# A change to a kernel

A Trainium2 kernel in Tile for eight cores. Each change is traced through the code before it is run; then its result is given, and at the end why.

## The inputs

From the reference program:

~~~python
kernel_name = 'mk_seq_postln_d2_jaxref_r4_6b682e'
~~~

The reference program's inputs, by name, type and shape, before any split over the cores:

~~~text
L0_attn_x: bfloat16 [8, 1024, 256]
L0_attn_qkv_weight: bfloat16 [768, 256]
L0_attn_proj_weight: bfloat16 [256, 256]
L0_attn_proj_bias: bfloat16 [256]
L0_ffn_router_w: bfloat16 [8, 256]
L0_ffn_router_b: bfloat16 [8]
L0_ffn_experts_inter: bfloat16 [7, 256, 1024]
L0_ffn_experts_out: bfloat16 [7, 1024, 256]
L1_attn_W_q: bfloat16 [256, 256]
L1_attn_W_k: bfloat16 [256, 256]
L1_attn_W_v: bfloat16 [256, 256]
L1_attn_b_q: bfloat16 [256]
L1_attn_b_k: bfloat16 [256]
L1_attn_b_v: bfloat16 [256]
L1_ffn_gate: bfloat16 [8, 256]
L1_ffn_corr_bias: bfloat16 [8]
L1_ffn_w1: bfloat16 [8, 128, 128]
L1_ffn_w2: bfloat16 [8, 128, 128]
L1_ffn_fc1_w: bfloat16 [128, 256]
L1_ffn_fc2_w: bfloat16 [256, 128]
L1_ffn_up_w: bfloat16 [1024, 256]
L1_ffn_down_w: bfloat16 [256, 1024]
~~~

## The kernel

This version passes the check below.

~~~python
from contextlib import ExitStack
import numpy as np
import ml_dtypes
import concourse.bass as bass
from concourse import mybir
from concourse.kernels.custom_comms.mesh import tile_mesh_allgather_device, tile_mesh_alltoall_device
from concourse.replica_groups import get_cc_xor_peer_info
GROUPS = [list(range(8))]
F = mybir.ActivationFunctionType
A = mybir.AluOpType
X = mybir.AxisListType.X
F32, BF, F16 = mybir.dt.float32, mybir.dt.bfloat16, mybir.dt.float16
U32 = mybir.dt.uint32
E = mybir.EngineType
CH = ((0, 1), (1, 1), (2, 2), (4, 2), (6, 1), (7, 1))
S = 160
NS = 7 * S
NK = (NS + 127) // 128
CAP = 1024.0
def input_shard_spec():
    return {}
def _consts():
    eye = np.eye(128)
    tri = np.triu(np.ones((128, 128)), 1)
    ones = np.ones((128, 128))
    blk = np.kron(np.eye(16), np.ones((8, 8)))
    blk16 = np.kron(np.eye(16), np.ones((8, 1)))
    iota = np.tile(np.arange(S)[None, :], (128, 1))
    slot = np.full((128, NK), -5.0)
    for k in range(NK):
        for p in range(128):
            s = k * 128 + p
            if s < NS:
                slot[p, k] = s % S
    i8 = np.tile(np.arange(8)[None, :], (128, 1))
    c16 = np.concatenate([eye, tri, ones, iota], 1).astype(np.float16)
    cb = np.concatenate([eye, ones], 1).astype(ml_dtypes.bfloat16)
    c32 = np.concatenate([blk, blk16, slot, i8, np.full((128, 1), 1e-5), np.full((128, 1), 1e-15 / 1024), np.ones((128, 1))], 1).astype(np.float32)
    lt = (np.arange(8)[None, :] < np.arange(8)[:, None]).astype(np.float32)
    return c16, cb, c32, lt
def kernel(tc, ins, outs):
    nc = tc.nc
    c16n, cbn, c32n, ltn = _consts()
    c16d, cbd, c32d, ltd = (nc.inline_tensor(a, name=n) for a, n in ((c16n, "k16"), (cbn, "kbf"), (c32n, "k32"), (ltn, "klt")))
    out = outs[0]
    with (
        tc.sbuf_pool(name="sb", bufs=1) as sb,
        tc.sbuf_pool(name="wk", bufs=2) as wk,
        ExitStack() as late,
        tc.tile_pool(name="dr", bufs=1, space=bass.MemoryType.DRAM) as dr,
        tc.manual_schedule(engines={E.SP}),
        ExitStack() as man,
    ):
        moe, att, psA = ExitStack(), ExitStack(), ExitStack()
        mp = moe.enter_context(tc.sbuf_pool(name="mp", bufs=1))
        x1p = moe.enter_context(tc.sbuf_pool(name="x1p", bufs=1))
        ap = att.enter_context(tc.sbuf_pool(name="ap", bufs=1))
        ps = [psA.enter_context(tc.psum_pool(name="psA", bufs=1))]
        nmm = [8]
        def mm512():
            return ps[0].tile([128, 512], F32, name="mm", bufs=nmm[0])
        def tr16(dt):
            return mm512()[:].bitcast(dt)
        cnt = [0]
        def ev(eng, o, i, func=F.Copy):
            if eng == "a":
                nc.scalar.activation(o, i, func)
            elif func == F.Relu:
                nc.vector.tensor_scalar(o, i, 0.0, None, op0=A.max)
            else:
                nc.vector.tensor_copy(o, i)
        def evac(o, i, func=F.Copy):
            cnt[0] += 1
            ev("a" if cnt[0] % 2 else "v", o, i, func)
        c16 = sb.tile([128, c16n.shape[1]], F16, name="c16")
        cb = sb.tile([128, cbn.shape[1]], BF, name="cb")
        c32 = sb.tile([128, c32n.shape[1]], F32, name="c32")
        lt = sb.tile([128, 8], F32, name="lt")
        eye16, tri16, ones16, iota16 = (c16[:, a:b] for a, b in ((0, 128), (128, 256), (256, 384), (384, 384 + S)))
        eyeb, onesb = cb[:, 0:128], cb[:, 128:256]
        blk, blk16, slotc, i8c = (c32[:, a:b] for a, b in ((0, 128), (128, 144), (144, 144 + NK), (144 + NK, 152 + NK)))
        epsc = c32[:, 152 + NK : 153 + NK]
        epsd = c32[:, 153 + NK : 154 + NK]
        onec = c32[:, 154 + NK : 155 + NK]
        x = ins["L0_attn_x"]
        qkvw = ap.tile([128, 6, 256], BF, name="qkvw")
        qsrc = ins["L0_attn_qkv_weight"].rearrange("(a p) c -> p a c", p=128)
        nc.scalar.dma_start(out=qkvw[:, 2:6], in_=qsrc[:, 2:6])
        nc.sync.dma_start(out=cb[:], in_=cbd[:, :])
        nc.scalar.preload_act_table_set("natural_log_exp_and_others")
        pid = nc.sync.partition_id()
        xb = ap.tile([128, 8, 256], BF, name="xb")
        xsrc = x[bass.ds(pid, 1)].rearrange("o (p t) c -> p (o t) c", t=8)
        for h in range(2):
            nc.sync.dma_start(out=xb[:, 4 * h : 4 * h + 4], in_=xsrc[:, 4 * h : 4 * h + 4])
        xi = sb.tile([128, 8, 256], BF, name="xi")
        xis = x.rearrange("b (j r) c -> j r b c", r=8)[:, bass.ds(pid, 1)].rearrange("j o b c -> j (o b) c")
        nc.scalar.dma_start(out=qkvw[:, 0:2], in_=qsrc[:, 0:2])
        for h in range(2):
            nc.sync.dma_start(out=xi[:, 4 * h : 4 * h + 4], in_=xis[:, 4 * h : 4 * h + 4])
        nc.sync.dma_start(out=c32[:], in_=c32d[:, :])
        nc.sync.dma_start(out=c16[:], in_=c16d[:, :])
        nc.sync.dma_start(out=lt[:], in_=ltd[bass.ds(pid, 1), :].to_broadcast([128, 8]))
        def load(name, shape, src, pool=None):
            t = (pool or sb).tile(shape, BF, name=name)
            nc.sync.dma_start(out=t[:], in_=src[:] if not isinstance(src, bass.AP) else src)
            return t
        projw = load("projw", [128, 2, 256], ins["L0_attn_proj_weight"].rearrange("(a p) c -> p a c", p=128))
        pb = load("pb", [1, 256], ins["L0_attn_proj_bias"].rearrange("(o c) -> o c", o=1))
        rw = load("rw", [8, 256], ins["L0_ffn_router_w"])
        rb = load("rb", [1, 8], ins["L0_ffn_router_b"].rearrange("(o c) -> o c", o=1))
        wi, wo = [], []
        def load_expert(e):
            wi.append(load(f"wi{e}", [128, 2, 1024], ins["L0_ffn_experts_inter"][e].rearrange("(a p) i -> p a i", p=128), mp))
            wo.append(load(f"wo{e}", [128, 8, 256], ins["L0_ffn_experts_out"][e].rearrange("(a p) c -> p a c", p=128), mp))
        load_expert(0)
        def transposes(dst3, blocks, ident, dt, eng=None):
            P = blocks[0].shape[0]
            t = tr16(dt)
            v = t[:, 0 : len(blocks) * P].rearrange("p (n q) -> p n q", q=P)
            for n, b in enumerate(blocks):
                nc.tensor.transpose(v[:, n, :], b, ident)
            (evac if eng is None else (lambda o, i: ev(eng, o, i)))(dst3, v)
        wqkvT = ap.tile([128, 2, 6, 128], BF, name="wqkvT")
        xbT = ap.tile([128, 2, 8, 128], BF, name="xbT")
        xiT = ap.tile([128, 2, 8, 128], BF, name="xiT")
        for c in range(2):
            transposes(wqkvT[:, c, 2:6], [qkvw[:, a, c * 128 : c * 128 + 128] for a in range(2, 6)], eyeb, BF)
        kk = ap.tile([128, 8, 256], BF, name="kk")
        vv = ap.tile([128, 8, 2, 130], BF, name="vv")
        nc.gpsimd.memset(vv[:, :, :, 128:130], 1.0)
        for h in range(2):
            for c in range(2):
                transposes(xbT[:, c, 4 * h : 4 * h + 4], [xb[:, t, c * 128 : c * 128 + 128] for t in range(4 * h, 4 * h + 4)], eyeb, BF)
        vkp = [mm512() for i in range(2)]
        def vk_acc(t):
            for i in range(2):
                nc.tensor.matmul(vkp[i][:, 0:129], lhsT=kk[:, t, i * 128 : i * 128 + 128], rhs=vv[:, t, i, 0:129], start=(t == 0), stop=(t == 7))
        for t in range(8):
            p = mm512()
            for c in range(2):
                nc.tensor.matmul(p[:], lhsT=xbT[:, c, t], rhs=wqkvT[:, c, 2:6].rearrange("p a q -> p (a q)"), start=(c == 0), stop=(c == 1))
            ev("av"[t % 2], kk[:, t], p[:, 0:256], F.Relu)
            ev("av"[t % 2], vv[:, t, :, 0:128], p[:, 256:512].rearrange("p (i q) -> p i q", i=2), F.Relu)
            if t > 1:
                vk_acc(t - 2)
        vk_acc(6)
        vk_acc(7)
        pay = ap.tile([128, 2, 9], F32, name="pay")
        for i in range(2):
            vm = wk.tile([128, 128], F32, name="vm")
            nc.vector.scalar_tensor_tensor(vm[:], vkp[i][:, 0:128], 1.0 / 1024, blk, op0=A.mult, op1=A.mult)
            nc.vector.reduce_sum(pay[:, i, 0:8], vm[:].rearrange("p (h e) -> p e h", e=8), axis=X)
            nc.vector.tensor_scalar(pay[:, i, 8:9], vkp[i][:, 128:129], 1.0 / 1024, None, op0=A.mult)
        vka = ap.tile([128, 16, 9], F32, name="vka")
        tile_mesh_allgather_device(tc, vka[:].rearrange("p (r i) f -> p r (i f)", r=8), pay[:].rearrange("p i f -> p (i f)"), "R p f -> S p R f", replica_groups=GROUPS)
        hold = sb.tile([1, 8], F32, name="hold")
        nc.sync.dma_start(out=hold[:], in_=vka[0:1, 0, 0:8])
        wq = load("wq", [128, 2, 256], ins["L1_attn_W_q"].rearrange("(a p) c -> p a c", p=128))
        wk_ = load("wk_", [128, 2, 256], ins["L1_attn_W_k"].rearrange("(a p) c -> p a c", p=128))
        wv = load("wv", [128, 2, 256], ins["L1_attn_W_v"].rearrange("(a p) c -> p a c", p=128))
        bq = load("bq", [128, 2], ins["L1_attn_b_q"].rearrange("(a p) -> p a", p=128))
        gate = load("gate", [8, 256], ins["L1_ffn_gate"])
        up = load("up", [128, 8, 256], ins["L1_ffn_up_w"].rearrange("(a p) c -> p a c", p=128))
        fc1 = load("fc1", [128, 256], ins["L1_ffn_fc1_w"])
        fc2 = load("fc2", [128, 2, 128], ins["L1_ffn_fc2_w"].rearrange("(a p) l -> p a l", p=128))
        w1 = load("w1", [128, 8, 128], ins["L1_ffn_w1"].rearrange("e i l -> i e l"))
        load_expert(1)
        w2 = load("w2", [128, 8, 128], ins["L1_ffn_w2"].rearrange("e l i -> l e i"))
        down = load("down", [128, 2, 1024], ins["L1_ffn_down_w"].rearrange("(a p) s -> p a s", p=128))
        for e in range(2, 4):
            load_expert(e)
        bv = load("bv", [128, 256], ins["L1_attn_b_v"].rearrange("(o c) -> o c", o=1).to_broadcast([128, 256]))
        cbias = load("cbias", [128, 8], ins["L1_ffn_corr_bias"].rearrange("(o c) -> o c", o=1).to_broadcast([128, 8]))
        for c in range(2):
            transposes(wqkvT[:, c, 0:2], [qkvw[:, a, c * 128 : c * 128 + 128] for a in range(2)], eyeb, BF)
        qT = ap.tile([128, 2, 8, 128], BF, name="qT")
        for h in range(2):
            for c in range(2):
                transposes(xiT[:, c, 4 * h : 4 * h + 4], [xi[:, t, c * 128 : c * 128 + 128] for t in range(4 * h, 4 * h + 4)], eyeb, BF, "a")
        for h in range(2):
            for i in range(2):
                p = mm512()
                for c in range(2):
                    nc.tensor.matmul(p[:], lhsT=wqkvT[:, c, i], rhs=xiT[:, c, 4 * h : 4 * h + 4].rearrange("p a q -> p (a q)"), start=(c == 0), stop=(c == 1))
                ev("a", qT[:, i, 4 * h : 4 * h + 4].rearrange("p a q -> p (a q)"), p[:], F.Relu)
        projT = sb.tile([128, 2, 2, 128], BF, name="projT")
        for c in range(2):
            transposes(projT[:, c], [projw[:, a, c * 128 : c * 128 + 128] for a in range(2)], eyeb, BF, "a")
        rwT = sb.tile([128, 2, 8], BF, name="rwT")
        transposes(rwT[:], [rw[:, c * 128 : c * 128 + 128] for c in range(2)], eyeb[0:8, 0:8], BF, "a")
        vkx = ap.tile([128, 16, 144], F16, name="vkx")
        blk_h = blk16.unsqueeze(1).to_broadcast([128, 16, 16])
        nc.gpsimd.tensor_tensor(vkx[:, :, 128:144], blk_h, vka[:, :, 8:9].to_broadcast([128, 16, 16]), op=A.mult)
        for h in range(4):
            r = slice(4 * h, 4 * h + 4)
            nc.vector.tensor_tensor(
                vkx[:, r, 0:128].rearrange("p r (h e) -> p r h e", e=8),
                vka[:, r, 0:8].unsqueeze(2).to_broadcast([128, 4, 16, 8]),
                blk16.unsqueeze(1).unsqueeze(3).to_broadcast([128, 4, 16, 8]),
                op=A.mult,
            )
        def ln_stats(src, mv):
            st = wk.tile([128, 6], F32, name="st", bufs=4)
            nc.vector.bn_stats(st[:], src)
            nc.vector.bn_aggr(mv, st[:])
        def ln_rstd(mv, n):
            l = wk.tile([128, 8], F32, name="lnl", bufs=4)
            nc.scalar.activation(l[:, 0:n], mv[:, :, 1], F.Ln, bias=epsc)
            nc.scalar.activation(mv[:, :, 1], l[:, 0:n], F.Exp, scale=-0.5)
        def ln_mul(mv):
            nc.vector.scalar_tensor_tensor(mv[:, :, 0], mv[:, :, 0], -1.0, mv[:, :, 1], op0=A.mult, op1=A.mult)
        def ln_fin(mv, n, mid=None):
            ln_rstd(mv, n)
            if mid is not None:
                mid()
            ln_mul(mv)
        def ln_apply(eng, dst, src, mv):
            if eng == "a":
                nc.scalar.activation(dst, src, F.Identity, bias=mv[:, 0:1], scale=mv[:, 1:2])
            else:
                nc.vector.tensor_scalar(dst, src, mv[:, 1:2], mv[:, 0:1], op0=A.mult, op1=A.add)
        pi = ap.tile([128, 8, 256], F16, name="pi")
        rec = ap.tile([128, 8, 32], F32, name="rec")
        lnd = ap.tile([128, 8, 32], F32, name="lnd")
        x1 = sb.tile([128, 8, 256], F16, name="x1")
        piT = ap.tile([128, 2, 8, 128], F16, name="piT")
        mv1 = sb.tile([128, 8, 2], F32, name="mv1")
        x1T = x1p.tile([128, 2, 8, 128], F16, name="x1T")
        lg = sb.tile([128, 8, 8], F32, name="lg")
        v8 = sb.tile([128, 8, 8], F32, name="v8")
        ix8 = sb.tile([128, 8, 8], U32, name="ix8")
        pps = {}
        def l0_a(g):
            ps_ = []
            for b in (2 * g, 2 * g + 1):
                p = mm512()
                for i in range(2):
                    nc.tensor.matmul(p[:, i * 144 : i * 144 + 144], lhsT=qT[:, i, b], rhs=vkx[:, 2 * b + i], start=True, stop=True)
                ps_.append((b, p[:, 0:288].rearrange("p (i n) -> p i n", i=2)))
            for b, pv in ps_:
                nc.scalar.activation(lnd[:, b].rearrange("p (i n) -> p i n", i=2), pv[:, :, 128:144], F.Ln, bias=epsd)
            nc.scalar.activation(rec[:, 2 * g : 2 * g + 2], lnd[:, 2 * g : 2 * g + 2], F.Exp, scale=-1.0)
            for b, pv in ps_:
                nc.vector.tensor_tensor(
                    pi[:, b].rearrange("p (i h e) -> p i h e", i=2, e=8),
                    pv[:, :, 0:128].rearrange("p i (h e) -> p i h e", e=8),
                    rec[:, b].rearrange("p (i h) -> p i h", i=2).unsqueeze(3).to_broadcast([128, 2, 16, 8]),
                    op=A.mult,
                )
        def pair_T(dst, src, g, eng):
            t = tr16(F16)
            v = t[:, 0:512].rearrange("p (c b q) -> p c b q", c=2, b=2)
            for b in range(2):
                for c in range(2):
                    nc.tensor.transpose(v[:, c, b], src[:, 2 * g + b, c * 128 : c * 128 + 128], eye16)
            ev(eng, dst[:, :, 2 * g : 2 * g + 2], v)
        def l0_c(g):
            pps[g] = []
            for b in (2 * g, 2 * g + 1):
                p = mm512()
                for c in range(2):
                    nc.tensor.matmul(p[:, 0:256], lhsT=piT[:, c, b], rhs=projT[:, c].rearrange("p a q -> p (a q)"), start=(c == 0), stop=False)
                nc.tensor.matmul(p[:, 0:256], lhsT=onesb[0:1, :], rhs=pb[:], start=False, stop=False)
                nc.tensor.matmul(p[:, 0:256], lhsT=eyeb, rhs=xi[:, b], start=False, stop=True)
                pps[g].append((b, p))
            sts = [wk.tile([128, 6], F32, name="st", bufs=4) for k in range(2)]
            for st, (b, p) in zip(sts, pps[g]):
                nc.vector.bn_stats(st[:], p[:, 0:256])
            for st, (b, p) in zip(sts, pps[g]):
                nc.vector.bn_aggr(mv1[:, b], st[:])
            ln_rstd(mv1[:, 2 * g : 2 * g + 2], 2)
        def l0_d(g):
            ln_mul(mv1[:, 2 * g : 2 * g + 2])
            for b, p in pps[g]:
                ln_apply("a", x1[:, b], p[:, 0:256], mv1[:, b])
        def l0_f(g):
            p = mm512()
            for k in range(2):
                b = 2 * g + k
                for c in range(2):
                    nc.tensor.matmul(p[:, k * 8 : k * 8 + 8], lhsT=x1T[:, c, b], rhs=rwT[:, c], start=(c == 0), stop=False)
                nc.tensor.matmul(p[:, k * 8 : k * 8 + 8], lhsT=onesb[0:1, :], rhs=rb[:], start=False, stop=True)
            nc.vector.tensor_copy(lg[:, 2 * g : 2 * g + 2].rearrange("p a b -> p (a b)"), p[:, 0:16])
            for b in (2 * g, 2 * g + 1):
                nc.vector.max(v8[:, b], lg[:, b])
            for b in (2 * g, 2 * g + 1):
                nc.vector.max_index(ix8[:, b], v8[:, b], lg[:, b])
        man.enter_context(tc.manual_schedule(engines={E.PE, E.Activation, E.DVE}))
        wqT = sb.tile([128, 2, 2, 128], BF, name="wqT")
        wkT = sb.tile([128, 2, 2, 128], BF, name="wkT")
        def prep_qk():
            for c in range(2):
                transposes(wqT[:, c], [wq[:, a, c * 128 : c * 128 + 128] for a in range(2)], eyeb, BF, "a")
                transposes(wkT[:, c], [wk_[:, a, c * 128 : c * 128 + 128] for a in range(2)], eyeb, BF, "a")
        M = sb.tile([128, 2, 256], F16, name="M")
        u = sb.tile([128, 2], F32, name="u")
        def prep_M():
            for a in range(2):
                p = mm512()
                for c in range(2):
                    nc.tensor.matmul(p[:, 0:256], lhsT=wqT[:, c, a], rhs=wkT[:, c].rearrange("p a q -> p (a q)"), start=(c == 0), stop=(c == 1))
                nc.scalar.activation(M[:, a], p[:, 0:256], F.Copy, scale=1.0 / 16)
                p = mm512()
                for c in range(2):
                    nc.tensor.matmul(p[:, 0:1], lhsT=wkT[:, c, a], rhs=bq[:, c : c + 1], start=(c == 0), stop=(c == 1))
                nc.scalar.activation(u[:, a : a + 1], p[:, 0:1], F.Copy, scale=1.0 / 16)
        gateT = sb.tile([128, 2, 8], BF, name="gateT")
        w1T = sb.tile([128, 8, 128], BF, name="w1T")
        w2T = sb.tile([128, 8, 128], BF, name="w2T")
        fc1T = sb.tile([128, 2, 128], BF, name="fc1T")
        fc2T = sb.tile([128, 2, 128], BF, name="fc2T")
        upT = sb.tile([128, 2, 8, 128], BF, name="upT")
        downT = sb.tile([128, 8, 2, 128], BF, name="downT")
        fills = [
            prep_qk,
            lambda: transposes(gateT[:], [gate[:, c * 128 : c * 128 + 128] for c in range(2)], eyeb[0:8, 0:8], BF, "a"),
            lambda: transposes(fc1T[:], [fc1[:, c * 128 : c * 128 + 128] for c in range(2)], eyeb, BF, "a"),
            lambda: transposes(fc2T[:], [fc2[:, a] for a in range(2)], eyeb, BF, "a"),
            lambda: transposes(upT[:, 0], [up[:, a, 0:128] for a in range(8)], eyeb, BF, "a"),
            lambda: transposes(upT[:, 1], [up[:, a, 128:256] for a in range(8)], eyeb, BF, "a"),
            lambda: transposes(w1T[:], [w1[:, e] for e in range(8)], eyeb, BF, "a"),
            lambda: transposes(w2T[:], [w2[:, e] for e in range(8)], eyeb, BF, "a"),
            lambda: transposes(downT[:, 0:4].rearrange("p k a q -> p (k a) q"), [down[:, a, k * 128 : k * 128 + 128] for k in range(4) for a in range(2)], eyeb, BF, "a"),
            lambda: transposes(downT[:, 4:8].rearrange("p k a q -> p (k a) q"), [down[:, a, k * 128 : k * 128 + 128] for k in range(4, 8) for a in range(2)], eyeb, BF, "a"),
        ]
        def fill(n=1):
            for f in fills[:n]:
                f()
            del fills[:n]
        stages = dict(
            A=l0_a,
            B=lambda g: pair_T(piT, pi, g, "a"),
            C=l0_c,
            D=l0_d,
            E=lambda g: pair_T(x1T, x1, g, "v"),
            F=l0_f,
            W=lambda g: fill(),
        )
        for step in "A0 A1 A2 B0 A3 B1 C0 B2 C1 D0 B3 C2 E0 D1 C3 F0 E1 D2 F1 E2 D3 F2 E3 F3".split():
            stages[step[0]](int(step[1]))
        att.close()
        gp = moe.enter_context(tc.sbuf_pool(name="gp", bufs=1, reuse_waits="tile"))
        B88 = [128, 8, 8]
        sh = sb.tile(B88, F32, name="sh")
        nc.vector.tensor_tensor(sh[:], lg[:], v8[:, :, 0:1].to_broadcast(B88), op=A.subtract)
        ex = sb.tile(B88, F32, name="ex")
        nc.scalar.activation(ex[:], sh[:], F.Exp)
        fill(6)
        i8b = i8c.unsqueeze(1).to_broadcast(B88)
        m0 = sb.tile(B88, F32, name="m0")
        nc.vector.tensor_tensor(m0[:], i8b, ix8[:, :, 0:1].to_broadcast(B88), op=A.is_equal)
        m1 = sb.tile(B88, F32, name="m1")
        nc.vector.tensor_tensor(m1[:], i8b, ix8[:, :, 1:2].to_broadcast(B88), op=A.is_equal)
        nc.vector.tensor_tensor(m0[:], m0[:], m1[:], op=A.add)
        nc.vector.tensor_tensor(m0[:], m0[:], ex[:], op=A.mult)
        mk = sb.tile(B88, F16, name="mk")
        nc.vector.tensor_scalar(mk[:], m0[:], 0.0, None, op0=A.is_gt)
        sm = sb.tile([128, 8], F32, name="sm")
        nc.vector.reduce_sum(sm[:], ex[:], axis=X)
        rs = sb.tile([128, 8], F32, name="rs")
        nc.vector.reciprocal(rs[:], sm[:])
        ws = sb.tile(B88, F32, name="ws")
        nc.vector.tensor_tensor(ws[:], m0[:], rs[:].unsqueeze(2).to_broadcast(B88), op=A.mult)
        mka = sb.tile([128, 8, 64], F16, name="mka")
        tile_mesh_allgather_device(tc, mka[:], mk[:].rearrange("p a b -> p (a b)"), "R p f -> S p R f", replica_groups=GROUPS)
        nc.sync.dma_start(out=hold[:], in_=mka[0:1, 0, 0:16].bitcast(F32))
        for e in range(4, 7):
            load_expert(e)
        def prefix(p, m3, extra):
            nc.tensor.matmul(p[:, 0:64], lhsT=tri16, rhs=m3.rearrange("p a b -> p (a b)"), start=True, stop=False)
            for b in range(7):
                nc.tensor.matmul(
                    p[:, 8 * (b + 1) : 64], lhsT=ones16, rhs=m3[:, b : b + 1].to_broadcast([128, 7 - b, 8]), start=False, stop=(b == 6 and extra is None)
                )
            if extra is not None:
                nc.tensor.matmul(p[:, 0:64], lhsT=eye16, rhs=extra.rearrange("p a b -> p (a b)"), start=False, stop=True)
        lrp = mm512()
        prefix(lrp, mk[:], None)
        lr = sb.tile(B88, F32, name="lr")
        lrp3 = lrp[:, 0:64].rearrange("p (a b) -> p a b", b=8)
        nc.vector.scalar_tensor_tensor(lr[:], lrp3, 1.0, mk[:], op0=A.add, op1=A.mult)
        nc.vector.tensor_scalar(lr[:], lr[:], -1.0, None, op0=A.add)
        nw = sb.tile([128, 8], F32, name="nw")
        G = gp.tile([128, 8, NS], F16, name="G")
        xgT = gp.tile([128, 2, NS], F16, name="xgT")
        def build_G(e):
            for b in range(8):
                nc.vector.tensor_scalar(
                    G[:, b, e * S : e * S + S], iota16, lr[:, b, e : e + 1], ws[:, b, e : e + 1], op0=A.is_equal, op1=A.mult
                )
        def gather(e):
            p = mm512()
            for c in range(2):
                for b in range(8):
                    nc.tensor.matmul(p[:, c * S : c * S + S], lhsT=x1[:, b, c * 128 : c * 128 + 128], rhs=G[:, b, e * S : e * S + S], start=(b == 0), stop=(b == 7))
            ev("a", xgT[:, :, e * S : e * S + S], p[:, 0 : 2 * S].rearrange("p (c s) -> p c s", c=2))
        x1n = gp.tile([128, 8, 256], F16, name="x1n")
        wov = sb.tile([128, 8, 7], F32, name="wov")
        lrk = sb.tile(B88, F16, name="lrk")
        ovm = sb.tile([128, 8, 7], F16, name="ovm")
        ovi = sb.tile([1, 8], mybir.dt.int32, name="ovi")
        def r2(b):
            return G[:, b, 512:1024].bitcast(F32)
        def extra(e):
            for h in range(2):
                for i in range(8):
                    p = mm512()
                    for c in range(2):
                        nc.tensor.matmul(p[:], lhsT=wi[e][:, c, i * 128 : i * 128 + 128], rhs=x1T[:, c, 4 * h : 4 * h + 4].rearrange("p a q -> p (a q)"), start=(c == 0), stop=(c == 1))
                    ev("v", G[:, i, 0:512], p[:], F.Relu)
                for b in range(4 * h, 4 * h + 4):
                    p = mm512()
                    for i in range(8):
                        q = b % 4 * 128
                        nc.tensor.matmul(p[:, 0:256], lhsT=G[:, i, q : q + 128], rhs=wo[e][:, i], start=(i == 0), stop=(i == 7))
                    nc.vector.scalar_tensor_tensor(r2(b), p[:, 0:256], wov[:, b, e : e + 1], r2(b), op0=A.mult, op1=A.add)
        msum = sb.tile(B88, F16, name="msum")
        msl = sb.tile(B88, F16, name="msl")
        mkl = sb.tile([128, 8, 64], F16, name="mkl")
        def positions():
            nc.vector.tensor_tensor(mkl[:], mka[:], lt[:].unsqueeze(2).to_broadcast([128, 8, 64]), op=A.mult)
            with nc.allow_low_precision("counts up to 8 are exact"):
                nc.vector.reduce_sum(msum[:].rearrange("p a b -> p (a b)"), mka[:].rearrange("p r f -> p f r"), axis=X)
                nc.vector.reduce_sum(msl[:].rearrange("p a b -> p (a b)"), mkl[:].rearrange("p r f -> p f r"), axis=X)
        def positions_b():
            posp = mm512()
            prefix(posp, msum[:], msl[:])
            kp = sb.tile(B88, F32, name="kp")
            nc.vector.scalar_tensor_tensor(kp[:], posp[:, 0:64].rearrange("p (a b) -> p a b", b=8), CAP, mk[:], op0=A.is_lt, op1=A.mult)
            nc.vector.scalar_tensor_tensor(kp[:], lr[:], 1.0, kp[:], op0=A.add, op1=A.mult)
            nc.vector.tensor_scalar(lrk[:], kp[:], -1.0, None, op0=A.add)
            nc.vector.tensor_scalar(nw[:], ws[:, :, 7], 1.0, None, op0=A.add)
            for b in range(8):
                nc.gpsimd.tensor_scalar(x1n[:, b], x1[:, b], nw[:, b : b + 1], None, op0=A.mult)
            nc.vector.scalar_tensor_tensor(wov[:], lrk[:, :, 0:7], float(S), ws[:, :, 0:7], op0=A.is_ge, op1=A.mult)
            nc.vector.tensor_scalar(ovm[:], wov[:], 0.0, None, op0=A.is_gt)
        def positions_c():
            tp = tr16(F16)
            nc.tensor.transpose(tp[0:64, 0:128], lrk[:].rearrange("p a b -> p (a b)"), eye16)
            lrT = sb.tile([64, 128], F16, name="lrT")
            nc.vector.tensor_copy(lrT[:], tp[0:64, 0:128])
            lrd = dr.tile([8, 8, 128], F16, name="lrd")
            nc.sync.dma_start(out=lrd[:].rearrange("e b j -> b e j"), in_=lrT[:])
            nc.gpsimd.memset(GT[:, NK - 1], -1.0)
            for e in range(7):
                s = e * S
                while s < e * S + S:
                    k, p0 = divmod(s, 128)
                    n = min(128 - p0, e * S + S - s)
                    nc.sync.dma_start(out=GT[p0 : p0 + n, k], in_=lrd[e].rearrange("b j -> (b j)").unsqueeze(0).to_broadcast([n, 1024]))
                    s += n
        def overflow():
            op_ = mm512()
            nc.tensor.matmul(op_[0:1, 0:56], lhsT=ones16[:, 0:1], rhs=ovm[:].rearrange("p a b -> p (a b)"), start=True, stop=True)
            ove = sb.tile([1, 8], F32, name="ove")
            nc.vector.reduce_sum(ove[:, 0:7], op_[0:1, 0:56].rearrange("p (a b) -> p b a", b=7), axis=X)
            nc.vector.reduce_sum(ove[:, 7:8], ove[:, 0:7], axis=X)
            nc.vector.tensor_scalar(ove[:], ove[:], 1.0, None, op0=A.min)
            nc.vector.tensor_copy(ovi[:], ove[:])
        GT = gp.tile([128, NK, 1024], F16, name="GT")
        oT = gp.tile([128, 2, NK * 128], F16, name="oT")
        nc.gpsimd.memset(oT[:, :, NS:], 0.0)
        og = gp.tile([128, NK, 2, 128], F16, name="og")
        hTs = {}
        def exp_up(e):
            hT = wk.tile([128, 8, S], F16, name="hT", bufs=3)
            for n_, g in enumerate(((0, 1, 2), (3, 4, 5), (6, 7))):
                p = mm512()
                for n, i in enumerate(g):
                    for c in range(2):
                        nc.tensor.matmul(p[:, n * S : n * S + S], lhsT=wi[e][:, c, i * 128 : i * 128 + 128], rhs=xgT[:, c, e * S : e * S + S], start=(c == 0), stop=(c == 1))
                ev("a", hT[:, g[0] : g[-1] + 1].rearrange("p a s -> p (a s)"), p[:, 0 : len(g) * S], F.Relu)
            hTs[e] = hT
        def exp_down(e):
            p = mm512()
            for c in range(2):
                for i in range(8):
                    nc.tensor.matmul(p[:, c * S : c * S + S], lhsT=wo[e][:, i, c * 128 : c * 128 + 128], rhs=hTs[e][:, i], start=(i == 0), stop=(i == 7))
            ev("a", oT[:, :, e * S : e * S + S], p[:, 0 : 2 * S].rearrange("p (c s) -> p c s", c=2))
        def ogt(k0, k1):
            transposes(og[:, k0:k1].rearrange("p k c q -> p (k c) q"), [oT[:, c, k * 128 : k * 128 + 128] for k in range(k0, k1) for c in range(2)], eye16, F16)
        build_G(0)
        gather(0)
        build_G(1)
        fill(1)
        prep_M()
        gather(1)
        busy = (E.PE, E.DVE)
        exp_up(0)
        for e in range(1, 7):
            if e + 1 < 7:
                build_G(e + 1)
                gather(e + 1)
            if e == 1:
                positions()
            if e == 2:
                positions_b()
            if e == 3:
                positions_c()
            if e == 4:
                overflow()
            exp_up(e)
            exp_down(e - 1)
            if e >= 5:
                for k in (3 * e - 15, 3 * e - 14, 3 * e - 13):
                    nc.vector.tensor_scalar(GT[:, k], GT[:, k], slotc[:, k : k + 1], None, op0=A.is_equal)
            if e == 5:
                ogt(0, 4)
        exp_down(6)
        for k in range(6, NK):
            nc.vector.tensor_scalar(GT[:, k], GT[:, k], slotc[:, k : k + 1], None, op0=A.is_equal)
        ogt(4, 7)
        ogt(7, 9)
        x2 = sb.tile([128, 8, 256], F16, name="x2")
        mv2 = sb.tile([128, 8, 2], F32, name="mv2")
        pend = None
        for b in range(8):
            p = mm512()
            for k in range(NK):
                nc.tensor.matmul(p[:, 0:256], lhsT=GT[:, k, b * 128 : b * 128 + 128], rhs=og[:, k].rearrange("p c q -> p (c q)"), start=(k == 0), stop=(k == NK - 1))
            nc.vector.tensor_tensor(r2(b), x1n[:, b], p[:, 0:256], op=A.add)
            ln_stats(r2(b), mv2[:, b])
            if pend is not None:
                ln_mul(mv2[:, pend : pend + 2])
                for k in (pend, pend + 1):
                    ln_apply("a", x2[:, k], r2(k), mv2[:, k])
                pend = None
            if b % 2:
                ln_rstd(mv2[:, b - 1 : b + 1], 2)
                pend = b - 1
        ln_mul(mv2[:, 6:8])
        for k in (6, 7):
            ln_apply("a", x2[:, k], r2(k), mv2[:, k])
        fill(3)
        over = nc.values_load(ovi[0:1, 7:8], engines=busy, min_val=0, max_val=1)
        for arm in tc.Switch({g: over for g in busy}, n=2):
            if arm:
                for e in range(7):
                    one = nc.values_load(ovi[0:1, e : e + 1], engines=busy, min_val=0, max_val=1)
                    for inner in tc.Switch({g: one for g in busy}, n=2):
                        if inner:
                            extra(e)
                for b in range(8):
                    ln_stats(r2(b), mv2[:, b])
                nc.vector.tensor_scalar(mv2[:, :, 1], mv2[:, :, 1], 1e-5, -0.5, op0=A.add, op1=A.pow)
                for b in range(8):
                    nc.vector.tensor_scalar(x2[:, b], r2(b), mv2[:, b, 0:1], mv2[:, b, 1:2], op0=A.subtract, op1=A.mult)
        xa = sb.tile([128, 8, 256], F16, name="xa")
        tile_mesh_alltoall_device(tc, xa[:], x2[:], replica_groups=GROUPS)
        moe.close()
        psA.close()
        fp = late.enter_context(tc.sbuf_pool(name="fp", bufs=1, reuse_waits="tile"))
        psB = late
        ps[0] = psB.enter_context(tc.psum_pool(name="psB", bufs=1, reuse_waits="tile"))
        every = [fp.tile([128, 7, n, 256], BF, name=f"every{g}") for g, (t0, n) in enumerate(CH)]
        nmm[0] = 4
        xaT = fp.tile([128, 2, 8, 128], F16, name="xaT")
        for h in range(2):
            for c in range(2):
                transposes(xaT[:, c, 4 * h : 4 * h + 4], [xa[:, t, c * 128 : c * 128 + 128] for t in range(4 * h, 4 * h + 4)], eye16, F16, "av"[c])
        def half(t3, c, h):
            return t3[:, c, 4 * h : 4 * h + 4].rearrange("p a q -> p (a q)")
        def big():
            return ps[0].tile([128, 1024], F32, name="S", bufs=2)
        gT = fp.tile([128, 2, 8, 128], F16, name="gT")
        def make_g(h):
            for a in range(2):
                p = mm512()
                for c in range(2):
                    nc.tensor.matmul(p[:], lhsT=M[:, c, a * 128 : a * 128 + 128], rhs=half(xaT, c, h), start=(c == 0), stop=(c == 1))
                if a:
                    nc.vector.tensor_scalar(half(gT, a, h), p[:], u[:, a : a + 1], None, op0=A.add)
                else:
                    nc.scalar.activation(half(gT, a, h), p[:], F.Identity, bias=u[:, a : a + 1])
        xav = fp.tile([128, 8, 256], F32, name="xav")
        for t in range(8):
            nc.gpsimd.tensor_tensor(xav[:, t], xa[:, t], bv[:], op=A.add)
        V = fp.tile([128, 8, 256], F16, name="V")
        x3 = fp.tile([128, 8, 256], F16, name="x3")
        x3T = fp.tile([128, 2, 8, 128], F16, name="x3T")
        mv3 = sb.tile([128, 8, 2], F32, name="mv3")
        st3 = {}
        def att_S(t):
            p = big()
            for h in range(2):
                for c in range(2):
                    nc.tensor.matmul(p[:, h * 512 : h * 512 + 512], lhsT=gT[:, c, t], rhs=half(xaT, c, h), start=(c == 0), stop=(c == 1))
            mx = wk.tile([128, 1], F32, name="mx", bufs=4)
            st3[t] = (p, mx)
        def att_M(t):
            p, mx = st3[t]
            nc.vector.reduce_max(mx[:], p[:], axis=X, negate=True)
        def att_E(t):
            p, mx = st3[t]
            P = fp.tile([128, 8, 128], F16, name="P", bufs=3)
            rsum = wk.tile([128, 1], F32, name="rsum", bufs=4)
            nc.scalar.activation(P[:].rearrange("p a q -> p (a q)"), p[:], F.Exp, bias=mx[:], accum_out=rsum[:])
            st3[t] = [P, rsum]
        def att_T(t):
            tt = tr16(F16)
            v = tt.rearrange("p (n q) -> p n q", q=128)
            for k in range(8):
                nc.tensor.transpose(v[:, k], st3[t][0][:, k], eye16)
            st3[t].append(v)
        def att_P(t):
            PT = fp.tile([128, 8, 128], F16, name="PT", bufs=2)
            ev("a", PT[:], st3[t][2])
            st3[t] = [PT, st3[t][1]]
        def att_V(t):
            PT, rsum = st3[t]
            rinv = wk.tile([128, 1], F32, name="rinv", bufs=4)
            nc.vector.reciprocal(rinv[:], rsum[:])
            p = mm512()
            for k in range(8):
                nc.tensor.matmul(p[:, 0:256], lhsT=PT[:, k], rhs=V[:, k], start=(k == 0), stop=(k == 7))
            r = wk.tile([128, 256], F32, name="r", bufs=4)
            nc.vector.scalar_tensor_tensor(r[:], p[:, 0:256], rinv[:], xav[:, t], op0=A.mult, op1=A.add)
            st3[t] = r
        def att_B(t):
            st = wk.tile([128, 6], F32, name="st", bufs=4)
            nc.vector.bn_stats(st[:], st3[t][:])
            return st
        def att_A(t):
            nc.vector.bn_aggr(mv3[:, t], att_B(t)[:])
        def att_L(t):
            l = wk.tile([128, 1], F32, name="l3", bufs=4)
            nc.scalar.activation(l[:], mv3[:, t, 1:2], F.Ln, bias=epsc)
            nc.scalar.activation(l[:], l[:], F.Exp, scale=-0.5)
            nc.gpsimd.tensor_scalar(x3[:, t], st3[t][:], mv3[:, t, 0:1], l[:], op0=A.subtract, op1=A.mult)
        def att_X(t):
            transposes(x3T[:, :, t], [x3[:, t, c * 128 : c * 128 + 128] for c in range(2)], eye16, F16, "v")
        def make_V(t):
            p = mm512()
            for k in range(2):
                for c in range(2):
                    nc.tensor.matmul(p[:, k * 256 : k * 256 + 256], lhsT=xaT[:, c, t + k], rhs=wv[:, c], start=(c == 0), stop=(c == 1))
            ev("a", V[:, t : t + 2].rearrange("p a q -> p (a q)"), p[:])
        wdB = [fp.tile([128, 8, 512], F16, name=f"wdB{h}") for h in range(2)]
        def gate_steps(h):
            B4 = [128, 4, 8]
            V_ = nc.vector
            def tile_(n, shape, dt=F32):
                return wk.tile(shape, dt, name=n, bufs=2)
            p = mm512()
            for t in range(4):
                for c in range(2):
                    nc.tensor.matmul(p[:, t * 8 : t * 8 + 8], lhsT=x3T[:, c, 4 * h + t], rhs=gateT[:, c], start=(c == 0), stop=(c == 1))
            e1 = tile_("e1", [128, 32])
            e2 = tile_("e2", [128, 32])
            nc.scalar.activation(e2[:], p[:, 0:32], F.Abs)
            nc.scalar.activation(e1[:], p[:, 0:32], F.Relu, scale=-1.0)
            nc.scalar.activation(e2[:], e2[:], F.Exp, scale=-1.0)
            nc.scalar.activation(e2[:], e2[:], F.Ln, bias=onec)
            yield
            V_.tensor_tensor(e1[:], e1[:], e2[:], op=A.add)
            sc = tile_("sc", B4)
            nc.scalar.activation(sc[:].rearrange("p a b -> p (a b)"), e1[:], F.Exp, scale=-1.0)
            yield
            sf = tile_("sf", B4)
            V_.tensor_tensor(sf[:], sc[:], cbias[:].unsqueeze(1).to_broadcast(B4), op=A.add)
            sg = sf[:].rearrange("p a (g k) -> p (a g) k", k=4)
            hi = tile_("hi", [128, 8, 2])
            lo = tile_("lo", [128, 8, 2])
            V_.tensor_tensor(hi[:], sg[:, :, 0:2], sg[:, :, 2:4], op=A.max)
            V_.tensor_tensor(lo[:], sg[:, :, 0:2], sg[:, :, 2:4], op=A.add)
            t1 = tile_("t1", [128, 8])
            t2 = tile_("t2", [128, 8])
            V_.tensor_tensor(t1[:], hi[:, :, 0], hi[:, :, 1], op=A.add)
            V_.tensor_tensor(t2[:], lo[:, :, 0], lo[:, :, 1], op=A.max)
            V_.tensor_tensor(t1[:], t1[:], t2[:], op=A.max)
            yield
            gs = t1[:].rearrange("p (a g) -> p a g", g=2)
            gm = tile_("gm", [128, 4, 2])
            V_.tensor_tensor(gm[:, :, 0], gs[:, :, 0], gs[:, :, 1], op=A.is_ge)
            V_.tensor_tensor(gm[:, :, 1], gs[:, :, 0], gs[:, :, 1], op=A.is_lt)
            V_.tensor_tensor(sg, sg, gm[:].rearrange("p a g -> p (a g)").unsqueeze(2).to_broadcast([128, 8, 4]), op=A.mult)
            v8b = tile_("v8b", B4)
            ix8b = tile_("ix8b", B4, U32)
            for t in range(4):
                V_.max(v8b[:, t], sf[:, t])
            yield
            for t in range(4):
                V_.max_index(ix8b[:, t], v8b[:, t], sf[:, t])
            yield
            i8b4 = i8c.unsqueeze(1).to_broadcast(B4)
            g0 = tile_("g0", B4)
            g1 = tile_("g1", B4)
            V_.tensor_tensor(g0[:], i8b4, ix8b[:, :, 0:1].to_broadcast(B4), op=A.is_equal)
            V_.tensor_tensor(g1[:], i8b4, ix8b[:, :, 1:2].to_broadcast(B4), op=A.is_equal)
            V_.tensor_tensor(g0[:], g0[:], g1[:], op=A.add)
            V_.tensor_tensor(g0[:], g0[:], sc[:], op=A.mult)
            yield
            gsum = tile_("gsum", [128, 4])
            V_.reduce_sum(gsum[:], g0[:], axis=X)
            V_.tensor_scalar(gsum[:], gsum[:], 1e-20, None, op0=A.add)
            V_.reciprocal(gsum[:], gsum[:])
            wd = tile_("wd", B4, F16)
            V_.tensor_tensor(wd[:], g0[:], gsum[:].unsqueeze(2).to_broadcast(B4), op=A.mult)
            yield
            tp = tr16(F16)
            nc.tensor.transpose(tp[0:32, 0:128], wd[:].rearrange("p a b -> p (a b)"), eye16)
            wdT = wk.tile([32, 128], F16, name="wdT")
            V_.tensor_copy(wdT[:], tp[0:32, 0:128])
            wdd = dr.tile([8, 4, 128], F16, name=f"wdd{h}")
            nc.sync.dma_start(out=wdd[:].rearrange("e b j -> b e j"), in_=wdT[:])
            nc.sync.dma_start(out=wdB[h][:], in_=wdd[:].rearrange("e b j -> e (b j)").unsqueeze(0).to_broadcast([128, 8, 512]))
            yield
        hs = fp.tile([128, 8, 1024], BF, name="hs")
        latT = sb.tile([128, 1024], F16, name="latT")
        cT = sb.tile([128, 1024], BF, name="cT")
        y = fp.tile([128, 8, 256], BF, name="y")
        mv4 = sb.tile([128, 8, 2], F32, name="mv4")
        acc, ras = [None, None], [None, None]
        def lat(h):
            p = mm512()
            for c in range(2):
                nc.tensor.matmul(p[:], lhsT=fc1T[:, c], rhs=half(x3T, c, h), start=(c == 0), stop=(c == 1))
            ev("a", latT[:, h * 512 : h * 512 + 512], p[:])
        def square(o, i, n):
            if n == 2:
                nc.gpsimd.tensor_tensor(o[:, 0], i[:, 0], i[:, 0], op=A.mult)
                nc.vector.tensor_tensor(o[:, 1], i[:, 1], i[:, 1], op=A.mult)
            else:
                nc.vector.tensor_tensor(o, i, i, op=A.mult)
        def U(h, s0, n=2):
            p = big() if n == 2 else mm512()
            for k in range(n):
                for c in range(2):
                    nc.tensor.matmul(p[:, k * 512 : k * 512 + 512], lhsT=upT[:, c, s0 + k], rhs=half(x3T, c, h), start=(c == 0), stop=(c == 1))
            hv = hs[:, s0 : s0 + n, h * 512 : h * 512 + 512]
            nc.scalar.activation(hv, p[:].rearrange("p (n q) -> p n q", q=512), F.Relu)
        def SU(h, s0, n=2):
            hv = hs[:, s0 : s0 + n, h * 512 : h * 512 + 512]
            square(hv, hv, n)
        def D(h, t):
            if t == 0:
                acc[h] = [None, None]
            if t % 2 == 0:
                acc[h][t // 2] = mm512()[:].rearrange("p (a q) -> p a q", q=256)
            for s in range(8):
                q = (4 * h + t) * 128
                nc.tensor.matmul(acc[h][t // 2][:, t % 2], lhsT=hs[:, s, q : q + 128], rhs=downT[:, s].rearrange("p a q -> p (a q)"), start=(s == 0 and t % 2 == 0), stop=False, skip_group_check=True)
        def R(h, e0, n=2):
            if e0 == 0:
                ras[h] = (fp.tile([128, 8, 512], BF, name="ra", bufs=1), fp.tile([128, 8, 512], BF, name=f"rq{h}"))
            ra, rq = ras[h]
            p = big() if n == 2 else mm512()
            for k in range(n):
                nc.tensor.matmul(p[:, k * 512 : k * 512 + 512], lhsT=w1T[:, e0 + k], rhs=latT[:, h * 512 : h * 512 + 512], start=True, stop=True)
            nc.scalar.activation(ra[:, e0 : e0 + n], p[:].rearrange("p (n q) -> p n q", q=512), F.Relu)
        def SR(h, e0, n=2):
            ra, rq = ras[h]
            nc.vector.tensor_tensor(rq[:, e0 : e0 + n], ra[:, e0 : e0 + n], ra[:, e0 : e0 + n], op=A.mult)
        def routed_w(h, es=(0, 2, 4, 6)):
            rq = ras[h][1]
            for e in es:
                nc.vector.tensor_tensor(rq[:, e : e + 2], rq[:, e : e + 2], wdB[h][:, e : e + 2], op=A.mult)
        def routed_down(h):
            p = big()[:, 0:512]
            for n, e in enumerate(range(8)):
                nc.tensor.matmul(p, lhsT=w2T[:, e], rhs=ras[h][1][:, e], start=(n == 0), stop=(n == 7))
            ev("a", cT[:, h * 512 : h * 512 + 512], p)
        r4 = {}
        def finish(t0, mid=(None, None)):
            h = t0 // 4
            for t in range(t0, t0 + 4):
                nc.tensor.matmul(acc[h][t % 4 // 2][:, t % 2], lhsT=cT[:, t * 128 : t * 128 + 128], rhs=fc2T[:].rearrange("p a q -> p (a q)"), start=False, stop=False, skip_group_check=True)
                nc.tensor.matmul(acc[h][t % 4 // 2][:, t % 2], lhsT=eye16, rhs=x3[:, t], start=False, stop=True, skip_group_check=True)
            for t in range(t0, t0 + 4, 2):
                st = [wk.tile([128, 6], F32, name="st", bufs=4) for k in range(2)]
                for k in range(2):
                    nc.vector.bn_stats(st[k][:], acc[h][t % 4 // 2][:, k])
                for k in range(2):
                    nc.vector.bn_aggr(mv4[:, t + k], st[k][:])
                ln_fin(mv4[:, t : t + 2], 2, mid[t % 4 // 2])
                for k in range(2):
                    ln_apply("a", y[:, t + k], acc[h][t % 4 // 2][:, k], mv4[:, t + k])
        def send(g):
            t0, n = CH[g]
            for arm in tc.SwitchCoreId([E.Pool], n=128):
                r = arm.logical % 8
                if r:
                    to = get_cc_xor_peer_info(arm.logical, r, node_id_4=arm.node_id_4)
                    cc.remote_dma(every[g][:, r - 1], y[:, t0 : t0 + n], remote_sem=cc.sems[g], pid=to.peer_pid, routing_id=to.peer_routing_id, dma_engine_mask=to.peer_dma_mask)
                elif g == 0:
                    cc.wait_entry_barrier(synchronizes=[e[:] for e in every])
        def receive(g):
            for arm in tc.SwitchCoreId([E.Pool], n=128):
                if arm.logical % 8 == 0:
                    inc = sum(bin(get_cc_xor_peer_info(arm.logical + q, q, node_id_4=arm.node_id_4).peer_dma_mask).count("1") for q in range(1, 8))
                    cc.wait_inc(cc.sems[g], inc, acquire=[every[g][:]])
        with (
            tc.manual_schedule(engines={E.Pool}),
            tc.collective(replica_groups=GROUPS, shared_outs=[e[:] for e in every], sems=len(CH)) as cc,
        ):
            make_g(0)
            att_S(0)
            att_M(0)
            for t in range(0, 8):
                st = None
                if 0 <= t - 1 < 8:
                    att_T(t - 1)
                if t < 7:
                    att_S(t + 1)
                if t < 8:
                    att_E(t)
                if t == 1:
                    make_g(1)
                if t < 2:
                    make_V(4 * t)
                    make_V(4 * t + 2)
                if 0 <= t - 2 < 8:
                    att_V(t - 2)
                if 0 <= t - 3 < 8:
                    att_L(t - 3)
                if 0 <= t - 4 < 8:
                    att_X(t - 4)
                if 0 <= t - 2 < 8:
                    st = att_B(t - 2)
                if t < 7:
                    att_M(t + 1)
                if st is not None:
                    nc.vector.bn_aggr(mv3[:, t - 2], st[:])
                if 0 <= t - 1 < 8:
                    att_P(t - 1)
            att_T(7)
            att_V(6)
            att_L(5)
            att_X(4)
            att_A(6)
            att_P(7)
            g0 = gate_steps(0)
            next(g0)
            att_L(6)
            U(0, 0)
            next(g0)
            att_V(7)
            att_A(7)
            att_X(5)
            U(0, 2)
            att_L(7)
            SU(0, 0)
            next(g0)
            U(0, 4)
            att_X(6)
            SU(0, 2)
            next(g0)
            next(g0)
            U(0, 6)
            next(g0)
            lat(0)
            R(0, 0)
            att_X(7)
            g1 = gate_steps(1)
            next(g1)
            next(g0)
            R(0, 2)
            next(g1)
            next(g0)
            lat(1)
            SU(0, 4)
            next(g1)
            R(0, 4)
            next(g1)
            SU(0, 6)
            R(0, 6)
            next(g1)
            SR(0, 0)
            next(g1)
            U(1, 0)
            next(g1)
            SR(0, 2)
            U(1, 2)
            D(0, 0)
            next(g1)
            SR(0, 4)
            SU(1, 0)
            U(1, 4)
            D(0, 1)
            SR(0, 6)
            routed_w(0, (0, 2))
            SU(1, 2)
            U(1, 6)
            D(0, 2)
            routed_w(0, (4, 6))
            SU(1, 4)
            R(1, 0)
            D(0, 3)
            SU(1, 6)
            R(1, 2)
            SR(1, 0)
            R(1, 4)
            routed_down(0)
            SR(1, 2)
            R(1, 6)
            SR(1, 4)
            D(1, 0)
            routed_w(1, (0,))
            SR(1, 6)
            finish(0, (lambda: routed_w(1, (2,)), lambda: routed_w(1, (4,))))
            routed_w(1, (6,))
            for g in range(3):
                send(g)
                receive(g)
            D(1, 1)
            D(1, 2)
            D(1, 3)
            routed_down(1)
            finish(4)
            for g in range(3, len(CH)):
                send(g)
                receive(g)
            for r in tc.Switch({E.SP: pid}, n=8):
                if r == 0:
                    for g, (t0, n) in enumerate(CH):
                        o = out.rearrange("b (j r) c -> j b r c", r=8)[:, :, t0 : t0 + n]
                        nc.sync.dma_start(out=o[:, 0], in_=y[:, t0 : t0 + n])
                        nc.sync.dma_start(out=o[:, 1:8], in_=every[g][:])
~~~

## The check

Each version is built for the chip and then run in the instruction-level simulator with its race detector on. The run must end, and the outputs must be finite and agree with the reference within bounds. A version can fail by a data race, a semaphore race, a deadlock, NaN or inf, wrong values, a read of memory that it has not written, or a refusal by the build. The simulator fills memory that was never written with NaN and refuses most reads of bytes that still belong to an earlier tile. Tile gives a tile its slot at its first write; tiles of one tag take their slots in the order in which the code first writes them, while other ready work may be reordered; a deadlock over slots is found when the kernel is built.

## Change 1, to the kernel above

~~~diff
--- before.py
+++ after.py
@@ -543,7 +543,19 @@
                             extra(e)
                 for b in range(8):
                     ln_stats(r2(b), mv2[:, b])
-                nc.vector.tensor_scalar(mv2[:, :, 1], mv2[:, :, 1], 1e-5, -0.5, op0=A.add, op1=A.pow)
+                u = wk.tile([128, 8], F32, name="nwu", bufs=1)
+                y = wk.tile([128, 8], F32, name="nwy", bufs=1)
+                z = wk.tile([128, 8], F32, name="nwz", bufs=1)
+                I32 = mybir.dt.int32
+                nc.vector.tensor_scalar(u[:], mv2[:, :, 1], 1e-5, None, op0=A.add)
+                nc.vector.tensor_scalar(z[:].bitcast(I32), u[:].bitcast(I32), 1, None, op0=A.logical_shift_right)
+                nc.vector.tensor_scalar(y[:].bitcast(I32), z[:].bitcast(I32), -1.0, float(0x5F3759DF), op0=A.mult, op1=A.add)
+                for _ in range(4):
+                    nc.vector.tensor_tensor(z[:], y[:], y[:], op=A.mult)
+                    nc.vector.tensor_tensor(z[:], z[:], u[:], op=A.mult)
+                    nc.vector.tensor_scalar(z[:], z[:], -0.5, 1.5, op0=A.mult, op1=A.add)
+                    nc.vector.tensor_tensor(y[:], y[:], z[:], op=A.mult)
+                nc.vector.tensor_copy(mv2[:, :, 1], y[:])
                 for b in range(8):
                     nc.vector.tensor_scalar(x2[:, b], r2(b), mv2[:, b, 0:1], mv2[:, b, 1:2], op0=A.subtract, op1=A.mult)
         xa = sb.tile([128, 8, 256], F16, name="xa")
~~~

### Trace

1. The diff has one hunk, inside `if arm:` of the overflow Switch.
- It removes one VectorE line, the `A.pow` on `mv2[:, :, 1]`.
- It adds three tiles of pool `wk`, each [128, 8] F32 with `bufs=1`: `u` (tag `nwu`), `y` (tag `nwy`) and `z` (tag `nwz`).
- It adds the Python name `I32`.
- It adds an add of 1e-5, an integer shift, an integer multiply-add, four Newton rounds of four VectorE instructions each, and a `tensor_copy` back into `mv2[:, :, 1]`.
- No PSUM bank, semaphore or DMA is touched by the added lines. The space added is 3 × 32 bytes per partition before padding, which is small.

2. Arithmetic of the arm. Is the seed right?
- `u` is var + 1e-5. `z` holds the bits of `u` shifted right by 1.
- The next line computes `-1.0 * z + 0x5F3759DF` on int32 views. The Trainium skill's VectorE page says compute is FP32 internally and exact only below 2^24, so the seed's bits are rounded.
- For var = 1 the bits are about 0x3F800000, shifted to 0x1FC00000. The difference is about 0x3F7759DF, or roughly 0.966. Rounding to a multiple of 64 or 128 moves it by about 1e-5 relative.
- One Newton round, y·(1.5 − 0.5·u·y²), brings 0.966 to about 0.998. Four rounds reach fp32 precision. The seed error is harmless.

3. Operand legality. All operands are SBUF tiles of 4-byte dtype starting at partition 0, and `bitcast(I32)` keeps the element size. The shift stands alone with `None` as second op, so raw-bit and arithmetic ops are not mixed in one instruction. The `tensor_tensor` lines that write in place use identical access patterns for input and output. Nothing in the printed lines refuses these.

4. Ordering inside the arm. Each added VectorE instruction reads what the one before wrote. These are tracked tiles (`u`, `z`, `y`, `mv2`), and Tile creates the waits from its access history. The following loop reads `mv2[:, b, 1:2]` after the `tensor_copy`. The chain is ordered.

5. New names: does any of `u`, `y`, `z`, `I32` already mean something in `kernel`?
- `z` and `I32` occur nowhere else in the printed code.
- `y` is bound later by `y = fp.tile([128, 8, 256], BF, name="y")`, before the first call of `finish`, `send` or the output DMAs. Those closures therefore see the `fp` tile, and `y` is harmless.
- `u` is bound earlier by `u = sb.tile([128, 2], F32, name="u")`. It is written by `nc.scalar.activation(u[:, a : a + 1], p[:, 0:1], F.Copy, scale=1.0 / 16)` in `prep_M`, and read in `make_g`.

6. Which object do these closures see? The hunk stands in the body of `kernel` itself: a `for arm in tc.Switch(...)` loop and an `if` open no new Python scope. So `u = wk.tile(...)` rebinds the same variable that `prep_M` and `make_g` close over.
- `prep_M()` is called after `fill(1)` and before the expert loop, so it still writes the `sb` tile.
- `make_g(0)` is called inside the `tc.collective` block and `make_g(1)` at t == 1, both after the Switch has been traced.
- The Python body of the arm must run at build time to emit the arm's instructions, whatever `over` is at run time. No line after the hunk binds `u` again.

7. So what does `make_g(0)` read?
- For a = 0 it emits `nc.scalar.activation(half(gT, a, h), p[:], F.Identity, bias=u[:, a : a + 1])` with `u` = tile `nwu`, column 0.
- For a = 1 it emits `nc.vector.tensor_scalar(half(gT, a, h), p[:], u[:, a : a + 1], None, op0=A.add)` with column 1.
- Shapes are [128, 1] in both cases, and `nwu` has 8 columns, so the build sees legal slices of a tile that has a traced write.
- `make_g(1)` does the same for the second half.

8. Who writes `nwu` at run time? Only `nc.vector.tensor_scalar(u[:], mv2[:, :, 1], 1e-5, ...)`, inside the arm guarded by `over`. Is that arm taken?
- `over` is `ovi[0:1, 7:8]`, which is 1 only when some kept token has `lrk >= 160`.
- `kp` keeps a token when its global position is below `CAP` = 1024. Tokens are dealt to cores by row modulo 8, so at most 1024 kept tokens per expert spread over 8 cores: about 128 per core and expert.
- The spread is roughly 9 to 10 tokens, so 160 lies over three deviations away. Over 56 core and expert pairs, almost all cores, and most likely all of them, skip the arm. This rests on ordinary router balance, since the drawn values are not printed.

9. What stands in `nwu` on a core that skips the arm? Tag `nwu` is new, `bufs=1`, in pool `wk`, which stays open for the whole kernel, and no other tile shares that tag's slot. Nothing ever wrote those bytes, so by the check's statement they hold NaN. They do not belong to an earlier tile, so the refusal of stale bytes does not apply.

10. Following the value. `gT[:, 0]` becomes `p + NaN`, and `gT[:, 1]` likewise. `att_S` multiplies `gT` with `xaT`, so the scores in `S` are NaN. `reduce_max` and `Exp` then carry it to `P`, `rsum`, `r`, `x3`, and onward to `y` and `out`. The first non-finite result is the ScalarE write of `gT` in `make_g(0)`.

11. If some core did take the arm, `nwu` would hold variance + 1e-5 per row. The bias would be finite but wrong, and the true `u` in `sb` would go unread. Other cores would still be NaN, so this case does not rescue the version.

12. Weighing. The Newton arithmetic, its operands and its ordering hold. The fault is the rebinding of `u`: `make_g` loses the vector computed by `prep_M` and reads a tile written only in the rare arm. At root it is a read of unwritten SBUF (close to G), but with memory filled with NaN and no refusal for that slot, it should show as NaN in `gT` and then in the output. The forecast is a failure by non-finite values.

Verdict before the run: it produces NaN or inf (chance of passing: 3 in 100).

### Result

The version read memory that it had not written, or went out of bounds.

~~~text
concourse.bass_interp.WorkerFailure: Worker process crashed during simulation: 1 (exit code 1), 2 (exit code 1), 4 (exit code 1), 5 (exit code 1), 7 (exit code 1), 8 (exit code 1)
Worker 1 raised RuntimeError: Attempt to read data for sbuf tensor nwu_2622 (id: 147) accessed memory that's uninitialized
(The other workers' errors are in this exception's `raised`, and on stderr.)
~~~

## Why change 1 failed

Another version passed the same check. Against the failing version:

~~~diff
--- before.py
+++ after.py
@@ -543,16 +543,16 @@
                             extra(e)
                 for b in range(8):
                     ln_stats(r2(b), mv2[:, b])
-                u = wk.tile([128, 8], F32, name="nwu", bufs=1)
+                vv = wk.tile([128, 8], F32, name="nwu", bufs=1)
                 y = wk.tile([128, 8], F32, name="nwy", bufs=1)
                 z = wk.tile([128, 8], F32, name="nwz", bufs=1)
                 I32 = mybir.dt.int32
-                nc.vector.tensor_scalar(u[:], mv2[:, :, 1], 1e-5, None, op0=A.add)
-                nc.vector.tensor_scalar(z[:].bitcast(I32), u[:].bitcast(I32), 1, None, op0=A.logical_shift_right)
+                nc.vector.tensor_scalar(vv[:], mv2[:, :, 1], 1e-5, None, op0=A.add)
+                nc.vector.tensor_scalar(z[:].bitcast(I32), vv[:].bitcast(I32), 1, None, op0=A.logical_shift_right)
                 nc.vector.tensor_scalar(y[:].bitcast(I32), z[:].bitcast(I32), -1.0, float(0x5F3759DF), op0=A.mult, op1=A.add)
                 for _ in range(4):
                     nc.vector.tensor_tensor(z[:], y[:], y[:], op=A.mult)
-                    nc.vector.tensor_tensor(z[:], z[:], u[:], op=A.mult)
+                    nc.vector.tensor_tensor(z[:], z[:], vv[:], op=A.mult)
                     nc.vector.tensor_scalar(z[:], z[:], -0.5, 1.5, op0=A.mult, op1=A.add)
                     nc.vector.tensor_tensor(y[:], y[:], z[:], op=A.mult)
                 nc.vector.tensor_copy(mv2[:, :, 1], y[:])
@@ -570,7 +570,7 @@
         xaT = fp.tile([128, 2, 8, 128], F16, name="xaT")
         for h in range(2):
             for c in range(2):
-                transposes(xaT[:, c, 4 * h : 4 * h + 4], [xa[:, t, c * 128 : c * 128 + 128] for t in range(4 * h, 4 * h + 4)], eye16, F16, "av"[c])
+                transposes(xaT[:, c, 4 * h : 4 * h + 4], [xa[:, t, c * 128 : c * 128 + 128] for t in range(4 * h, 4 * h + 4)], eye16, F16, "aa"[c])
         def half(t3, c, h):
             return t3[:, c, 4 * h : 4 * h + 4].rearrange("p a q -> p (a q)")
         def big():
@@ -581,7 +581,7 @@
                 p = mm512()
                 for c in range(2):
                     nc.tensor.matmul(p[:], lhsT=M[:, c, a * 128 : a * 128 + 128], rhs=half(xaT, c, h), start=(c == 0), stop=(c == 1))
-                if a:
+                if a and h:
                     nc.vector.tensor_scalar(half(gT, a, h), p[:], u[:, a : a + 1], None, op0=A.add)
                 else:
                     nc.scalar.activation(half(gT, a, h), p[:], F.Identity, bias=u[:, a : a + 1])
~~~

The hunk sits in the body of `kernel`; `for arm in tc.Switch(...)` and `if arm:` open no Python scope. Its `u = wk.tile([128, 8], F32, name="nwu", bufs=1)` therefore rebinds the `u` that `prep_M` and `make_g` close over. `prep_M()` has already run and filled the old `sb` tile of [128, 2]. `make_g(0)` runs later and takes `bias=u[:, a : a + 1]` and `u[:, a : a + 1]` from `nwu`.

The only writer of `nwu` is `tensor_scalar(u[:], mv2[:, :, 1], 1e-5, ...)` inside the arm guarded by `over`. A core that skips the arm has never written those bytes, and the simulator stops at the read: "sbuf tensor nwu_2622 ... accessed memory that's uninitialized". The message names the tensor but not the reader; inside the arm every read of `nwu` follows that write, so the refused read is one of those in `make_g`.

The deciding rule is Python's name binding in the code, plus the check's refusal of unwritten reads, which the message shows. In hunk 1, `vv = wk.tile(...)` and its uses leave `u` alone, which cures the fault. The old `vv` is used only by the `memset`, the `ev` lines that write it and `vk_acc` that reads it, all traced earlier, so taking that name harms nothing.

A chip would be harmed too (not run): the bias would be whatever bytes lay there, or variances, never the vector of `prep_M`. In the passing kernel nothing rebound `u`.

The trace in hindsight. The cause was reached, but the forecast form was wrong: it expected non-finite values, and the run ended at the read itself. Steps 5 to 8 decided it, with the shadowed `u` and the one writer behind `over`.

Step 10 is false: "The first non-finite result is the ScalarE write of `gT`"; the read was refused before any such result. Step 11's "Other cores would still be NaN" is false in the same way. Step 12 is false: "no refusal for that slot"; the message is a refusal for `nwu`.

Step 8's skipped arm rested on a guess about router balance. The result settles it for worker 1; six workers crashed, but only worker 1's error is printed. The arithmetic recounts: 8 × 7 = 56 pairs, seed about 0.966, then about 0.998. No second fault was named.

To carry over. When a change adds local names inside an `if` or `for` arm of a large kernel function, check each name against variables that closures read later. If one is rebound, ask whether the new tile is written on the path where the arm is skipped.
